# A change to a kernel

A Trainium2 kernel in raw Bass. Each change is traced through the code before it is run; then its result is given, and at the end why.

## The inputs

From the reference program:

~~~python
kernel_name = 'mk_vit_tower_d1_tok_img768_r4_5db87c'
~~~

The reference program's inputs, by name, type and shape:

~~~text
x: float32 [4, 3, 112, 112]
L0_tok_w: float32 [192, 3, 8, 8]
L0_tok_b: float32 [192]
L0_attn_qkv_w: float32 [576, 192]
L0_attn_qkv_b: float32 [576]
L0_attn_out_w: float32 [192, 192]
L0_attn_out_b: float32 [192]
L0_ffn_Wr: float32 [16, 192]
L0_ffn_W1: float32 [16, 192, 768]
L0_ffn_b1: float32 [16, 768]
L0_ffn_W2: float32 [16, 768, 192]
L0_ffn_b2: float32 [16, 192]
~~~

## The kernel

This version passes the check below. Parts that the changes do not touch are left out, as marked.

~~~python
from contextlib import ExitStack
import concourse.bass as bass
from concourse import mybir
F32 = mybir.dt.float32
BF16 = mybir.dt.bfloat16
U32 = mybir.dt.uint32
I32 = mybir.dt.int32
ALU = mybir.AluOpType
ACT = mybir.ActivationFunctionType
AX = mybir.AxisListType.X
P = 128
IMG = 4
TP = 98
NQ = 2 * TP
NT = 2 * IMG
TOK = NT * TP
D = 192
KC = 96
H, HD = 12, 16
PARTS = 3
# ... lines 21 to 27 stand in the diff
NOV = 12
ROW = D + 2
RING = 8
EOG = 4
LAST = NE - 1
W2R = FC * D + FC
HALF = P // 2
PAIRS = FC // 2
W1R = PAIRS * 3 * P
XS_LOADS = ((0, 4), (4, 10), (10, 16))
GATHERED, EARLY = 3, 2
# ... lines 39 to 45 stand in the diff
AWAKE_VALUES = 3
WARM_SCALES = 2
GROUP = 4
PROBS = 2 * GROUP
MAGIC = 12582912.0
BIG = 65536.0
LARGE = 1e30
EPS = 1e-5
BANKS = (5, 6, 7)
FILL_HEAD, FILL_TAIL = 4, 0
C_ID, C_MAGIC, C_EXPERT, C_E128, C_THR, C_TRI16, C_OVC, C_I12, C_LT = 0, 128, 140, 156, 172, 178, 434, 450, 462
C_PICK = C_LT + TP
C_N = C_PICK + H
def schedule():
    order = [(kind, 0, 0) for kind in ("A1", "A2", "A3", "S1", "S2")]
    order += [(kind, 1, 0) for kind in ("A1", "A2", "A3", "S1", "S2")]
    beside = {0: ("A1", 2), 2: ("A2", 2), 4: ("A3", 2), 6: ("S1", 2), 8: ("S2", 2)}
    for s in range(H):
        order.append(("B", 0, s))
# ... lines 65 to 77 stand in the diff
            beside[9], beside[11] = [("L", late)], [("E1", late), ("V", last)]
        done = 0
        for s in range(H):
            order.append(("C", b, s))
            if b + 1 < IMG:
                order += [("B", b + 1, done + i) for i in range(counts[s])]
                done += counts[s]
            order += [(kind, c, 0) for kind, c in beside.get(s, []) if 0 <= c < IMG]
    order += [("E2", late, 0), ("D1", last, 0), ("D2", last, 0), ("Q", late, 0), ("G", late, 0), ("E3", late, 0),
              ("D3", last, 0), ("L", last, 0), ("E1", last, 0), ("E2", last, 0), ("Q", last, 0), ("G", last, 0),
              ("E3", last, 0)]
    return order
def vit_block(nc, xp, wtok, tokb, wqkv, wout, wr, w1, w2, b2, consts, out):
    order = schedule()
    piece, free_from, users = {}, {bank: 0 for bank in BANKS}, {bank: 0 for bank in BANKS}
    for at, (kind, b, _) in enumerate(order):
        if kind in ("B", "C", "L", "G", "Q", "V", "S1", "S2", "R"):
            continue
        for i in range(2 if kind in ("A2", "D1") else 1):
            bank = min(BANKS, key=lambda x: free_from[x])
            if (kind, b) == ("E3", IMG - 1):
                bank = COUNTS_BANK
            assert free_from[bank] <= at + 1
            piece[kind, b, i] = bank, users[bank], len(piece)
            users[bank] += 1
            free_from[bank] = (order.index(("S2", b, 0)) if kind == "A2" else at) + 1
    with ExitStack() as ctx:
        def sb(name, shape, dt=F32):
            return ctx.enter_context(nc.sbuf_tensor(name, shape, dt))
        def sem(name):
            return ctx.enter_context(nc.semaphore(name))
        ps = ctx.enter_context(nc.psum_tensor("ps", [P, 8, 512], F32))
        halves_out = nc.dram_tensor("halves_out", (2 * TOK + (EOG + 1) * CAP, D), F32, kind="Internal").ap()
        slots = nc.dram_tensor("slots", ((NE + NOV) * CAP, ROW), F32, kind="Internal").ap()
        parts_out = nc.dram_tensor("parts_out", (IMG, PARTS, 2 * D, NQ), BF16, kind="Internal").ap()
        con = sb("con", [P, C_N])
        x_sb = sb("x_sb", [TP, 2 * TOK])
        warm = sb("warm", [P, 2])
        xq = sb("xq", [KC, 2, TOK], BF16)
        wt_sb = sb("wt_sb", [KC, 2 * D])
        wtq = sb("wtq", [KC, 2, D], BF16)
        amax = sb("amax", [KC, 2])
# ... lines 120 to 127 left out
        minus = sb("minus", [P, P], BF16)
# ... lines 129 to 135 left out
        xn1 = sb("xn1", [TP, NT, D])
        xnT = sb("xnT", [P, 2, NQ])
        token_room = sb("token_room", [P, TOK])
        pick_room = sb("pick_room", [P, TOK + 2])
        parts = sb("parts", [P, PARTS, TILES * NQ], BF16)
        room = sb("room", [P, 3 * H * NQ])
        qst, kst = (room[:, 3 * H * NQ // 2 * i:3 * H * NQ // 2 * (i + 1)].bitcast(BF16)
# ... lines 143 to 150 stand in the diff
        oT = sb("oT", [P, 2, 3, NQ])
        rec = sb("rec", [TP, 2, H])
        otok = sb("otok", [TP, 2, D])
        oTT = sb("oTT", [P, 2, NQ])
        rows = [sb(f"rows{k}", [TP, NT, ROW]) for k in range(2)]
        base = xn1
        xn2T = sb("xn2T", [P, 2, NQ])
# ... lines 158 to 179 left out
        def view(width):
            taken[0] += width
            return room[:, taken[0] - width:taken[0]]
        xs = view(NE * ROW).rearrange("p (e c) -> p e c", e=NE)
        xsT = view(9 * CAP).rearrange("p (b k n) -> p b k n", b=3, k=3)
        extra_hT = (parts[:, :, :].rearrange("p q n -> p (q n)")[:, 0:2 * FC * CAP].bitcast(F32)
                    .rearrange("p (m n) -> p m n", m=FC))
        xe = view(GATHERED * D).rearrange("p (e d) -> p e d", e=GATHERED)
        eo = view(2 * D).rearrange("p (b d) -> p b d", b=2)
        eog = view((EOG + 1) * D).rearrange("p (b d) -> p b d", b=EOG + 1)
# ... lines 190 to 193 left out
        one_hot, last_id = pick_room[:, 0:TOK], pick_room[:, TOK:TOK + 2]
        split_in = [x_sb[:, 0:NT * D].rearrange("p (t d) -> p t d", t=NT), h]
        extra_cmp = view(NE * NE)[0:TP, :]
        extra_e = view(3 * NE)[0:TP, :].rearrange("p (i e) -> p i e", i=3)
        extra_val = view(2 * NT * NE)[0:TP, :].rearrange("p (i t e) -> p i t e", i=2, t=NT)
        extra_sel = view(2 * NT * NE)[0:TP, :].rearrange("p (k t e) -> p k t e", k=2, t=NT)
        extra_slotf = view(2 * NT)[0:TP, :].rearrange("p (k t) -> p k t", k=2)
        extra_slot = view(2 * NT)[0:TP, :].bitcast(U32).rearrange("p (k t) -> p k t", k=2)
        extra_idf = view(NOV + 1)[0:1, :]
        extra_id = view(NOV + 1)[0:1, :].bitcast(I32)
        ident = con[:, C_ID:C_ID + P]
        con_in, x_in, wt_in, small_in, row_in, pad_in = (sem(n) for n in
            ("con_in", "x_in", "wt_in", "small_in", "row_in", "pad_in"))
        ring_in = [sem(f"ring_in{i}") for i in range(RING)]
        scales_ready, clipped, weights_quantised = sem("scales_ready"), sem("clipped"), sem("weights_quantised")
        dve_link, pool_link = sem("dve_link"), sem("pool_link")
        pool_set = sem("pool_set")
        padded = sem("padded")
        amax_ready, amax_turned, scale_diag, scale_spread, quantised = (sem(n) for n in
            ("amax_ready", "amax_turned", "scale_diag", "scale_spread", "quantised"))
        tok_done, h_ready, xn1_ready = sem("tok_done"), sem("h_ready"), sem("xn1_ready")
        misc_ready = sem("misc_ready")
        bank_read = {bank: sem(f"bank_read{bank}") for bank in BANKS}
        var_ready, rstd_ready = sem("var_ready"), sem("rstd_ready")
# ... lines 218 to 224 stand in the diff
            ("xn2_ready", "lexp_ready", "mask_ready", "slot_ready", "base_ready", "rows_ready"))
        halves_zeroed, scattered = sem("halves_zeroed"), sem("scattered")
        xs_in = [sem(f"xs_in{i}") for i in range(len(XS_LOADS))]
        t_done, xsT_ready, w1_done, gelu_done, w2_done, eo_ready, eog_ready = (sem(n) for n in
            ("t_done", "xsT_ready", "w1_done", "gelu_done", "w2_done", "eo_ready", "eog_ready"))
        added = [sem(f"added{i}") for i in range(EOG)]
        numbered, ids_known, chosen = sem("numbered"), sem("ids_known"), sem("chosen")
        halves_in = [sem(f"halves_in{c}") for c in range(IMG // 2)]
        last_sum, picked, summed, both_ready, out_ready, out_done = (sem(n) for n in
            ("last_sum", "picked", "summed", "both_ready", "out_ready", "out_done"))
        acc_ready, counted, counts_read, extra_known, extra_scattered = (sem(n) for n in
            ("acc_ready", "counted", "counts_read", "extra_known", "extra_scattered"))
        numbers_set, numbers_ready, outside_ready, within_ready, at_slot_ready, early_in = (sem(n) for n in
            ("numbers_set", "numbers_ready", "outside_ready", "within_ready", "at_slot_ready", "early_in"))
        extra_seen, extras_out = sem("extra_seen"), sem("extras_out")
        second_known, second_ready, gates_ready = sem("second_known"), sem("second_ready"), sem("gates_ready")
        extra_in, extra_turned, extra_x, extra_w1, extra_gelu, extra_w2, extra_sum, extra_out, extra_added = (
            sem(n) for n in ("extra_in", "extra_turned", "extra_x", "extra_w1", "extra_gelu", "extra_w2",
                             "extra_sum", "extra_out", "extra_added"))
        def load_of(e):
            return next(i for i, (first, end) in enumerate(XS_LOADS) if first <= e < end)
        block = ctx.enter_context(nc.Block())
        def bank_of(kind, b, i=0):
            return piece[kind, b, i][0]
        def bank_is_free(pe, kind, b, i=0):
            bank, turn, _ = piece[kind, b, i]
            if turn:
                pe.wait_ge(bank_read[bank], turn)
        def prob(n):
            return probs[n // GROUP % 2][:, n % GROUP]
        def computed(eng, kind, b, i=0):
            eng.wait_ge(misc_ready, piece[kind, b, i][2] + 1)
        def read_out(eng, kind, b, i=0):
            bank, turn, _ = piece[kind, b, i]
            eng.wait_ge(bank_read[bank], turn + 1)
        def freed_by(kind, b, i=0):
            return bank_read[piece[kind, b, i][0]]
# ... lines 262 to 267 left out
        def turned_in(bank):
            return ps[:, bank:bank + 2, 0:CAP].rearrange("p h (k n) -> p k h n", k=2)
# ... lines 270 to 277 left out
        def bring_half(eng, k):
# ... lines 279 to 282 left out
            for c in range(0, IMG, 2):
                at = TOK * k + NQ * c
                eng.dma_start(split_in[k][:, 2 * c:2 * c + 4, :],
                              halves_out[at:at + 2 * NQ, :].rearrange("(t p) d -> p t d", p=TP)
                              ).then_inc(halves_in[c // 2], 16)
        def store_out(eng, c):
            eng.wait_ge(out_ready, c + 1)
            eng.dma_start(out[NQ * c:NQ * (c + 1), :].rearrange("(t p) d -> p t d", p=TP),
                          base[:, 2 * c:2 * c + 2, :]).then_inc(out_done, 16)
        @block.sync
        def _(sp):
            sp.dma_start(x_sb[0:KC, :], xp).then_inc(x_in, 16)
# ... lines 295 to 301 left out
            def load_second(e):
                r = e % RING
                sp.dma_start(ring2[:, r, :], w2[e]).then_inc(ring_in[r], 16)
                sp.dma_start(ringb[:, r, :], b2[e:e + 1, :].to_broadcast([P, D])).then_inc(ring_in[r], 16)
# ... lines 306 to 310 left out
            def load_stacks(b):
                for p in range(PARTS):
                    sp.wait_ge(part_stored[p], 16 * (b + 1))
                    for i, stack in ((0, qst), (1, kst)):
# ... lines 315 to 318 left out
            for kind, b, s in order:
                if kind == "S2":
                    store_parts(b)
                if kind == "S2" and b < 3:
                    load_stacks(b)
                if kind == "R":
                    sp.wait_ge(st_done, H * (b - 2))
                    load_stacks(b)
                if kind == "C" and s % 3 == 1:
                    sp.wait_ge(st_done, H * b + s)
# ... lines 329 to 332 left out
                if kind == "E1" and b == 0:
                    sp.dma_start(halves_out[0:2 * TOK, :].rearrange("(t p) d -> p t d", p=TP),
                                 padrow[0:TP, 0, 0:D].unsqueeze(1).to_broadcast([TP, 2 * NT, D])
                                 ).then_inc(halves_zeroed, 16)
            sp.wait_ge(st_done, H * IMG)
# ... lines 338 to 340 left out
            for i, (first, end) in enumerate(XS_LOADS):
                sp.dma_start(xs[:, first:end, :],
                             slots[first * CAP:end * CAP, :].rearrange("(e p) c -> p e c", p=CAP)
# ... lines 344 to 348 left out
            def load_extra(i):
# ... lines 350 to 354 left out
                sp.dma_start(ringb[:, 0, :], b2[bass.ds(e, 1), :].to_broadcast([P, D])).then_inc(extra_in, 16)
# ... lines 356 to 370 left out
        def image(ap, b):
            return ap.rearrange("p (k n) -> p k n", k=2)[:, :, NQ * b:NQ * (b + 1)]
        @block.gpsimd
        def _(pool):
# ... lines 375 to 377 left out
            nc.gpsimd.iota(padrow[:, :, ROW - 1:ROW].bitcast(U32), pattern=[[CAP, EOG + 1], [0, 1]], base=2 * TOK,
                           channel_multiplier=1).then_inc(pool_set, 1)
            pool.wait_ge(pool_link, 1)
            for k in range(2):
                nc.gpsimd.tensor_copy(rows[k][:, :, ROW - 1:ROW].bitcast(U32),
                                      tokid[:, k, :].unsqueeze(2)).then_inc(pool_set, 1)
            nc.gpsimd.memset(vaug[:, :, :, :, HD:32], 1.0).then_inc(pool_set, 1)
# ... lines 385 to 397 stand in the diff
                nc.gpsimd.tensor_tensor(rstd[:, some], var[:, some], power[:, some], ALU.pow).then_inc(rstd_ready, 1)
            pool_links = [2]
            def link(ins):
                pool_links[0] += 1
                ins.then_inc(pool_link, 1)
                pool.wait_ge(pool_link, pool_links[0])
# ... lines 404 to 420 left out
            for kind, b, _ in order:
                if kind == "D3":
# ... lines 423 to 450 left out
            def extra_tile(i):
                pool.wait_ge(extra_out, i + 1)
                pool.sem_inc(extra_seen, 1)
# ... lines 454 to 460 left out
            pool.sem_inc(extras_out, 1)
        def bring_group(act, group):
            act.wait_ge(pv_done, group + 1)
            b = group // 3
            if b >= 2:
                computed(act, "D1", b - 2, 1)
            nc.scalar.copy(oT[:, b % 2, group % 3, :],
                           ps[:, 4, 0:NQ]).then_inc(oT_ready, 1)
        @block.scalar
        def _(act):
            act.dma_start(con[:, :], consts).then_inc(con_in, 16)
            act.wait_ge(pool_link, 2)
            nc.scalar.activation(warm[:, 0:1], padrow[:, 0, 0:1], ACT.Exp)
            act.dma_start(rowb[:, :], tokb.to_broadcast([TP, D])).then_inc(row_in, 16)
            act.wait_ge(pool_set, 1)
            for i in range(EOG):
                act.dma_start(slots[0:NE * CAP, :].rearrange("(t i p) c -> i p t c", i=EOG, p=CAP)[i],
                              padrow[:, i, :].unsqueeze(1).to_broadcast([P, NE // EOG, ROW])).then_inc(pad_in, 16)
            act.dma_start(slots[NE * CAP:(NE + NOV) * CAP, :].rearrange("(t p) c -> p t c", p=CAP),
                          padrow[:, EOG, :].unsqueeze(1).to_broadcast([P, NOV, ROW])).then_inc(pad_in, 16)
# ... lines 481 to 487 stand in the diff
                                     bias=con[0:KC, C_MAGIC:C_MAGIC + 1]).then_inc(quantised, 1)
            def take_parts(b, p):
                for i, (at, width) in enumerate(((0, XW), (XW, YW))):
                    if p == 0:
                        computed(act, "A2", b, i)
                        if b:
# ... lines 494 to 497 left out
                    nc.scalar.copy(parts[:, p, at:at + width],
                                   ps[:, bank_of("A2", b, i), 0:width]).then_inc(part_ready, 1)
                    if p == PARTS - 1:
                        act.wait_ge(part_ready, 2 * PARTS * b + 2 * p + i + 1)
                        act.sem_inc(freed_by("A2", b, i), 1)
            for kind, b, s in order:
                if kind in ("A1", "D2", "E1"):
                    pb = ps[0:KC, bank_of(kind, b), 0:2 * NQ].rearrange("p (k n) -> p k n", k=2)
                    computed(act, kind, b)
                if kind == "A1":
                    if b:
                        computed(act, "A3", b - 1)
                    nc.scalar.copy(xnT[0:KC, :, :], pb).then_inc(freed_by(kind, b), 1)
                if kind in ("A2", "S1", "S2"):
                    take_parts(b, ("A2", "S1", "S2").index(kind))
                if kind == "A3":
                    computed(act, kind, b)
# ... lines 515 to 518 left out
                    nc.scalar.copy(vaug[:, b % 3, :, :, 0:HD],
                                   ps[0:TP, bank_of(kind, b), 0:2 * D].rearrange("p (t h d) -> p t h d", t=2, h=H)
                                   ).then_inc(freed_by(kind, b), 1)
                if kind == "C":
                    n = H * b + s
                    act.wait_ge(st_done, n + 1)
                    if n >= PROBS:
                        act.wait_ge(pv_done, n // GROUP - 1)
                    nc.scalar.activation(prob(n),
                                         ps[0:TP, 2 + n % 2, 0:2 * NQ].rearrange("p (k n) -> p k n", k=2),
# ... lines 529 to 533 left out
                if kind == "D2":
                    if b:
                        read_out(act, "D3", b - 1)
                    nc.scalar.copy(oTT[0:KC, :, :], pb).then_inc(freed_by(kind, b), 1)
                if kind == "E1":
                    if b:
                        read_out(act, "E2", b - 1)
                    nc.scalar.copy(xn2T[0:KC, :, :], pb).then_inc(freed_by(kind, b), 1)
                    nc.scalar.copy(rows[1][:, 2 * b:2 * b + 2, 0:D], rows[0][:, 2 * b:2 * b + 2, 0:D]
                                   ).then_inc(rows_ready, 1)
                if kind == "Q":
                    read_out(act, "E2", b)
# ... lines 546 to 557 left out
            def later_tile(i):
                extra_first(i)
                act.wait_ge(extra_w2, 2 * i + 2)
                nc.scalar.copy(warm[0:1, 1:2], con[0:1, 0:1])
# ... lines 562 to 579 left out
        @block.vector
        def _(dve):
            links = [0]
            def link(ins):
                links[0] += 1
                ins.then_inc(dve_link, 1)
                dve.wait_ge(dve_link, links[0])
# ... lines 587 to 592 stand in the diff
            V.tensor_reduce(amax[:, 1:2], wt_sb[:, :], AX, ALU.max,
                            apply_absolute_value=True).then_inc(amax_ready, 1)
            dve.wait_ge(x_in, 16)
            V.tensor_reduce(amax[:, 0:1], x_sb[0:KC, :], AX, ALU.max,
                            apply_absolute_value=True).then_inc(amax_ready, 1)
            dve.wait_ge(amax_turned, 1)
            link(V.tensor_reduce(qs[:, 0:1], ps[0:2, 5, 0:KC], AX, ALU.max))
            link(V.tensor_scalar(qs[:, 1:2], qs[:, 0:1], 1e-8, 1.0 / 127.0, ALU.max, ALU.mult))
            V.tensor_scalar(qs[:, 2:4], con[0:2, C_ID:C_ID + 2], qs[:, 1:2], None, ALU.mult).then_inc(scale_diag, 1)
            dve.wait_ge(scale_spread, 1)
            link(V.tensor_copy(sc[:, 0:2], ps[:, 5, 256:258]))
            link(V.tensor_tensor(sc[:, 2:3], sc[:, 0:1], sc[:, 1:2], ALU.mult))
# ... lines 605 to 607 left out
            V.tensor_scalar(halves, halves, sc[0:KC, 4:5], 127.0, ALU.mult, ALU.min).then_inc(dve_link, 1)
            links[0] += 1
            for b in range(IMG):
                V.tensor_scalar(image(x_sb[0:KC, :], b), image(x_sb[0:KC, :], b), sc[0:KC, 3:4], 127.0,
                                ALU.mult, ALU.min).then_inc(dve_link, 1)
                links[0] += 1
                if b == 0:
                    dve.wait_ge(dve_link, links[0] - 1)
                    link(V.tensor_scalar(halves, halves, -127.0, MAGIC, ALU.max, ALU.add))
                    V.tensor_scalar(wtq[:, :, :], halves, MAGIC, None, ALU.subtract).then_inc(weights_quantised, 1)
                else:
                    dve.wait_ge(dve_link, links[0])
                V.tensor_scalar(image(x_sb[0:KC, :], b), image(x_sb[0:KC, :], b), -127.0, MAGIC,
                                ALU.max, ALU.add).then_inc(clipped, 1)
            def embed(b):
                dve.wait_ge(tok_done, b + 1)
                V.scalar_tensor_tensor(h[:, 2 * b:2 * b + 2, :],
                                       ps[0:TP, b, 0:2 * D].rearrange("p (t d) -> p t d", t=2), sc[0:TP, 2:3],
                                       rowb[:, :].unsqueeze(1).to_broadcast([TP, 2, D]),
                                       ALU.mult, ALU.add).then_inc(h_ready, 1)
# ... lines 628 to 636 left out
            def normalise(tiles, dst, done):
                for t in tiles:
                    V.tensor_scalar(dst[:, t, 0:D], h[:, t, :], mv[:, t, 0:1], rstd[:, t:t + 1],
                                    ALU.subtract, ALU.mult).then_inc(done, 1)
            def over_experts(ap):
                return ap.unsqueeze(2).to_broadcast([TP, 2, NE])
            def constant(c):
                return con[0:TP, c:c + NE].unsqueeze(1).to_broadcast([TP, 2, NE])
            def choose(b):
                t2 = slice(2 * b, 2 * b + 2)
                logits = ps[0:TP, bank_of("E2", b), 0:2 * NE].rearrange("p (t e) -> p t e", t=2)
# ... lines 648 to 653 left out
                link(V.tensor_tensor(oh[:, :, t2, :],
                                     con[0:TP, C_EXPERT:C_EXPERT + NE].unsqueeze(1).unsqueeze(1)
                                     .to_broadcast([TP, 2, 2, NE]),
                                     best_at[:, :, 0:2].rearrange("p t k -> p k t").unsqueeze(3)
                                     .to_broadcast([TP, 2, 2, NE]), ALU.is_equal))
# ... lines 659 to 661 left out
                V.tensor_tensor(lg[:, :, :], logits, over_experts(best[:, :, 0]),
                                ALU.subtract).then_inc(freed_by("E2", b), 1)
                V.tensor_tensor(second[:, :], best[:, :, 1], best[:, :, 0], ALU.subtract).then_inc(second_known, 1)
                if b >= EARLY:
                    dve.wait_ge(mask_ready, b + 1)
                    V.tensor_scalar(outside[:, b - EARLY, :, :], maskb[:, :, :], -BIG, BIG, ALU.mult,
                                    ALU.add).then_inc(outside_ready, 1)
            def weigh(b):
# ... lines 670 to 672 left out
                link(V.reciprocal(rows[0][:, t2, D:D + 1], lsum[:, :].unsqueeze(2)))
                dve.wait_ge(second_ready, b + 1)
                V.tensor_tensor(rows[1][:, t2, D:D + 1], rows[0][:, t2, D:D + 1], second_exp[:, :].unsqueeze(2),
                                ALU.mult).then_inc(gates_ready, 1)
            def ranks_of(b):
                return ps[0:TP, bank_of("E3", b), 0:2 * NE].rearrange("p (t e) -> p t e", t=2)
# ... lines 679 to 687 left out
            def read_ranks(b):
                t2 = slice(2 * b, 2 * b + 2)
                ranks = ranks_of(b)
                link(V.tensor_scalar(big[:, :, :], ranks, float(CAP), BIG, ALU.is_ge, ALU.mult))
                V.tensor_tensor(rkv[:, t2, :], ranks, constant(C_E128), ALU.add).then_inc(freed_by("E3", b), 1)
            def place(b):
                t2 = slice(2 * b, 2 * b + 2)
                read_out(dve, "E3", b)
                link(V.tensor_tensor(big[:, :, :], big[:, :, :], rkv[:, t2, :], ALU.add))
                for k in range(2):
                    last = V.tensor_tensor(sel[:, k, :, :], oh[:, k, t2, :], big[:, :, :], ALU.mult)
# ... lines 699 to 709 left out
                dve.wait_ge(h_ready, b + 1)
                moments(range(2 * b, 2 * b + 2))
            first_norm(IMG - 1)
            dve.wait_ge(numbers_set, 1)
            V.tensor_copy(slot_no, slot_int).then_inc(numbers_ready, 1)
            for kind, b, i in order:
                if kind == "B":
# ... lines 717 to 737 stand in the diff
                    for j in range(2):
                        computed(dve, kind, b, j)
                        heads = ps[0:TP, bank_of(kind, b, j), 0:3 * P].rearrange("p (h d) -> p h d", d=32)
                        link(V.reciprocal(rec[:, j, :], heads[:, :, HD]))
                        V.tensor_tensor(otok[:, j, :].rearrange("p (h d) -> p h d", h=H), heads[:, :, 0:HD],
                                        rec[:, j, :].unsqueeze(2).to_broadcast([TP, H, HD]),
                                        ALU.mult).then_inc(freed_by(kind, b, j), 1)
                if kind == "D3":
                    computed(dve, kind, b)
                    V.tensor_tensor(h[:, 2 * b:2 * b + 2, :],
                                    ps[0:TP, bank_of(kind, b), 0:2 * D].rearrange("p (t d) -> p t d", t=2),
                                    h[:, 2 * b:2 * b + 2, :], ALU.add).then_inc(freed_by(kind, b), 1)
                    read_out(dve, kind, b)
                    moments(range(2 * b, 2 * b + 2))
                if kind == "L":
# ... lines 753 to 759 left out
                if kind == "E2":
                    computed(dve, kind, b)
# ... lines 762 to 766 left out
                if kind == "E3":
                    computed(dve, kind, b)
# ... lines 769 to 793 left out
            def count_tiles():
                dve.wait_ge(counted, 1)
                V.tensor_tensor(cmp6, ps[0:TP, COUNTS_BANK, 0:NE].unsqueeze(2).to_broadcast([TP, NE, 6]),
                                con[0:TP, C_THR:C_THR + 6].unsqueeze(1).to_broadcast([TP, NE, 6]),
# ... lines 798 to 801 left out
                link(V.tensor_tensor(square, of.unsqueeze(1).to_broadcast([TP, NE, NE]),
                                     con[0:TP, C_TRI16:C_TRI16 + NE * NE].rearrange("p (e f) -> p e f", e=NE),
                                     ALU.mult))
                link(V.tensor_reduce(upto, square, AX, ALU.add))
                link(V.tensor_tensor(start, upto, of, ALU.subtract))
                link(V.scalar_tensor_tensor(start, start, float(CAP), con[0:TP, C_OVC:C_OVC + NE],
                                            ALU.mult, ALU.add))
            def find_extra():
                def all_tiles(ap):
                    return ap.unsqueeze(1).to_broadcast([TP, NT, NE])
                val, small = extra_val[:, 0, :, :], extra_val[:, 1, :, :]
                link(V.tensor_tensor(small, rkv[:, :, :], all_tiles(con[0:TP, C_E128:C_E128 + NE]), ALU.subtract))
                link(V.tensor_scalar(small, small, float(CAP), BIG, ALU.is_lt, ALU.mult))
# ... lines 815 to 838 left out
            def extra_tile(i):
# ... lines 840 to 846 left out
                V.tensor_scalar(eog[:, EOG, :], eo[:, 0, :], xs[:, 0, D:D + 1], None,
                                ALU.mult).then_inc(extra_out, 1)
# ... lines 849 to 851 left out
            def pick_last():
# ... lines 853 to 859 left out
                V.tensor_scalar(one_hot, one_hot, last_id[:, 0:1], xs[:, LAST, D:D + 1],
                                ALU.is_equal, ALU.mult).then_inc(chosen, 1)
# ... lines 862 to 868 left out
            for e in range(LAST):
# ... lines 870 to 883 left out
                V.tensor_scalar(eog[:, e % EOG, :], eo[:, e % 2, :], xs[:, e, D:D + 1], None,
                                ALU.mult).then_inc(eog_ready, 1)
# ... lines 886 to 897 left out
            for c, two in enumerate(pairs):
# ... lines 899 to 902 left out
            for c, two in enumerate(pairs):
# ... lines 904 to 911 left out
        def _(pe):
            mm, tr = nc.tensor.matmul, nc.tensor.transpose
            def stay_awake(count, bank):
                for _ in range(count):
                    mm(ps[:, bank, :], con[:, 0:64].bitcast(BF16), con[:, 0:256].bitcast(BF16), start=True, stop=True)
            def warm_up(columns):
                mm(ps[:, 7, 0:columns], ones[:, :], con[:, 0:columns], start=True, stop=True)
            pe.wait_ge(con_in, 16)
            pe.wait_ge(amax_ready, 2)
            tr(ps[0:2, 5, 0:KC], amax[:, :], ident[0:KC, 0:KC]).then_inc(amax_turned, 1)
            pe.wait_ge(scale_diag, 1)
            mm(ps[:, 5, 256:258], ones[0:2, :], qs[:, 2:4], start=True, stop=True).then_inc(scale_spread, 1)
# ... lines 924 to 926 left out
            for t in range(NT):
                if t % 2 == 0:
                    if t:
                        warm_up(P)
                    pe.wait_ge(quantised, t // 2 + 1)
                for k in range(2):
                    last = mm(ps[0:TP, t // 2, D * (t % 2):D * (t % 2 + 1)], xq[:, k, TP * t:TP * (t + 1)],
                              wtq[:, k, :], start=(k == 0), stop=(k == 1))
                if t % 2:
# ... lines 936 to 942 stand in the diff
                b = GROUP * group // H
                if kt == 0:
                    pe.wait_ge(exp_done, GROUP * (group + 1))
                    if GROUP * group % H == 0:
                        read_out(pe, "A3", b)
                    if group == 0:
# ... lines 949 to 951 left out
                for j in range(GROUP):
                    n = GROUP * group + j
                    last = mm(ps[32 * j:32 * j + 32, 4, 0:NQ], vaug[:, b % 3, kt, n % H, :],
                              prob(n)[:, kt, :], start=(kt == 0), stop=(kt == 1), skip_group_check=True)
                if kt == 1:
                    last.then_inc(pv_done, 1)
            def turned_scores(n):
                b, s = divmod(n, H)
# ... lines 960 to 968 stand in the diff
                    pe.wait_ge(bank_read[bank], users[bank])
                else:
                    pe.wait_ge(oT_ready, IMG * H // GROUP)
                pe.wait_ge(early_in, 16)
                for k in range(2):
                    mm(ps[:, bank, CAP * k:CAP * (k + 1)], xe[:, e, HALF * k:HALF * k + P], ident,
                       start=(k == 0), stop=False, skip_group_check=True)
            def gather_image(b, e):
                pe.wait_ge(at_slot_ready, 2 * (e + 1) if b == EARLY else 2 * (GATHERED + e + 1))
                for i in range(2):
                    for k in range(2):
                        last = mm(ps[:, GATHER_BANKS[e], CAP * k:CAP * (k + 1)],
                                  rows[0][:, 2 * b + i, HALF * k:HALF * k + P],
                                  at_slot[:, 2 * (b - EARLY) + i, CAP * e:CAP * (e + 1)], start=False,
                                  stop=(b == IMG - 1 and i == 1), skip_group_check=True)
                        if b == IMG - 1 and i == 1:
                            last.then_inc(t_done, 1)
            for kind, b, s in order:
                if kind in ("A1", "A3", "N", "D2", "D3", "E1", "E2", "E3"):
                    bank_is_free(pe, kind, b)
                    bank = bank_of(kind, b)
                if kind == "A1":
                    for t in range(2):
                        pe.wait_ge(xn1_ready, 2 * b + t + 1)
                        for k in range(2):
                            last = tr(ps[0:KC, bank, NQ * k + TP * t:NQ * k + TP * (t + 1)],
                                      xn1[:, 2 * b + t, KC * k:KC * (k + 1)], ident[0:TP, 0:TP])
                    last.then_inc(misc_ready, 1)
                if kind == "A2":
                    read_out(pe, "A1", b)
                    for i, tiles in ((0, (0, 1)), (1, (2,))):
                        bank_is_free(pe, kind, b, i)
                        for n, tile in enumerate(tiles):
                            for k in range(2):
                                last = mm(ps[:, bank_of(kind, b, i), NQ * n:NQ * (n + 1)],
                                          wqkv_sb[:, k, P * tile:P * (tile + 1)], xnT[:, k, :],
                                          start=(n == 0 and k == 0), stop=False, skip_group_check=True)
                        last.then_inc(misc_ready, 1)
                if kind in ("S1", "S2"):
                    p = ("S1", "S2").index(kind)
                    for i, (at, width) in enumerate(((0, XW), (XW, YW))):
                        pe.wait_ge(part_ready, 2 * PARTS * b + 2 * p + i + 1)
                        mm(ps[:, bank_of("A2", b, i), 0:width], minus[:, :], parts[:, p, at:at + width],
                           start=False, stop=(p == 1), skip_group_check=True).then_inc(rest_ready, 1)
                if kind == "A3":
                    for t in range(2):
                        for k in range(2):
                            last = mm(ps[0:TP, bank, D * t:D * (t + 1)], xnT[:, k, TP * t:TP * (t + 1)],
                                      wqkv_sb[:, k, 2 * D:3 * D], start=(k == 0), stop=(k == 1))
                    last.then_inc(misc_ready, 1)
                if kind == "B":
                    n = H * b + s
                    if s == 0:
# ... lines 1022 to 1055 stand in the diff
                    stay_awake(AWAKE_VALUES, FILL_TAIL)
                    values(IMG * H // GROUP - 1, 0)
                    values(IMG * H // GROUP - 1, 1)
                if kind == "D1":
                    for t in range(2):
                        bank_is_free(pe, kind, b, t)
                    for r in range(3):
                        pe.wait_ge(oT_ready, 3 * b + r + 1)
                        for t in range(2):
                            last = tr(ps[0:TP, bank_of(kind, b, t), P * r:P * (r + 1)],
                                      oT[:, b % 2, r, TP * t:TP * (t + 1)], ident)
                            if r == 2:
                                last.then_inc(misc_ready, 1)
                if kind == "D2":
                    for t in range(2):
                        read_out(pe, "D1", b, t)
                        for k in range(2):
                            last = tr(ps[0:KC, bank, NQ * k + TP * t:NQ * k + TP * (t + 1)],
                                      otok[:, t, KC * k:KC * (k + 1)], ident[0:TP, 0:TP])
                    last.then_inc(misc_ready, 1)
                if kind == "D3":
                    read_out(pe, "D2", b)
                    for t in range(2):
                        for k in range(2):
                            last = mm(ps[0:TP, bank, D * t:D * (t + 1)], oTT[:, k, TP * t:TP * (t + 1)],
                                      wo_sb[:, k, :], start=(k == 0), stop=(k == 1))
                    last.then_inc(misc_ready, 1)
                if kind == "E1":
                    for t in range(2):
                        pe.wait_ge(xn2_ready, 2 * b + t + 1)
                        for k in range(2):
                            last = tr(ps[0:KC, bank, NQ * k + TP * t:NQ * k + TP * (t + 1)],
                                      rows[0][:, 2 * b + t, KC * k:KC * (k + 1)], ident[0:TP, 0:TP])
                    last.then_inc(misc_ready, 1)
                if kind == "E2":
                    read_out(pe, "E1", b)
                    for t in range(2):
                        for k in range(2):
                            last = mm(ps[0:TP, bank, NE * t:NE * (t + 1)], xn2T[:, k, TP * t:TP * (t + 1)],
                                      wr_sb[:, k, :], start=(k == 0), stop=(k == 1))
                    last.then_inc(misc_ready, 1)
                if (kind, b) == ("D3", IMG - 1):
                    gather_early(0)
                stay_awake(AWAKE.get((kind, b), 0), FILL_HEAD if kind in ("A1", "A3", "S2") else FILL_TAIL)
                if (kind, b) == ("E2", IMG - 1):
                    gather_image(EARLY, 0)
                if kind == "E3":
# ... lines 1103 to 1105 left out
                    mm(ps[0:TP, bank, 0:NE], ltb[:, :], maskb[:, 0, :], start=True, stop=False)
                    mm(ps[0:TP, bank, 0:NE], onesb[:, :], acc[:, b, :], start=False, stop=True)
                    mm(ps[0:TP, bank, NE:2 * NE], ltb[:, :], maskb[:, 1, :], start=True, stop=False)
                    mm(ps[0:TP, bank, NE:2 * NE], onesb[:, :], maskb[:, 0, :], start=False, stop=False)
                    mm(ps[0:TP, bank, NE:2 * NE], onesb[:, :], acc[:, b, :], start=False,
                       stop=True).then_inc(misc_ready, 1)
            def count():
                pe.wait_ge(acc_ready, IMG)
                pe.wait_ge(bank_read[COUNTS_BANK], users[COUNTS_BANK])
                mm(ps[0:TP, COUNTS_BANK, 0:NE], onesb[:, :], acc[:, IMG, :], start=True, stop=True).then_inc(counted, 1)
            upper_lower = slice(0, HALF), slice(HALF, P)
            def turn(e, bank, done):
                for k in range(2):
                    for half, rows in enumerate(upper_lower):
                        last = tr(ps[:, bank + half, HALF * k:HALF * (k + 1)], xs[rows, e, HALF * k:HALF * k + P],
                                  ident[rows, rows])
# ... lines 1122 to 1138 left out
            def second(out_halves, hidden, r, m, done):
                for out_half, rows in zip(out_halves, upper_lower):
                    last = mm(out_half, hidden[rows, m, :], ring2[rows, r, D * m:D * (m + 1)],
# ... lines 1142 to 1144 left out
            def turn_extra(i):
                pe.wait_ge(extra_in, 64 * i + 64)
                for k in range(2):
                    last = tr(ps[:, 2, CAP * k:CAP * (k + 1)], xs[:, 0, HALF * k:HALF * k + P], ident)
# ... lines 1149 to 1207 left out
            for t in range(NT):
                last = mm(ps[0:TP, t // 2, D * (t % 2):D * (t % 2 + 1)], one_hot[:, TP * t:TP * (t + 1)],
                          eo[:, LAST % 2, :], start=True, stop=True)
                if t % 2:
                    last.then_inc(picked, 1)
def constants():
    import numpy as np
    c = np.zeros((P, C_N), np.float32)
    p = np.arange(P)
    c[:, C_ID:C_ID + P] = np.eye(P)
# ... lines 1218 to 1225 stand in the diff
    c[:, C_OVC:C_OVC + NE] = (NE - 1) * CAP - CAP * e
    c[:, C_I12:C_I12 + NOV] = np.arange(NOV)
    c[:, C_LT:C_LT + TP] = p[:, None] < np.arange(TP)[None, :]
    return c
def kernel(**inputs):
    import numpy as np
    import concourse.bacc as bacc
    from concourse import mybir as mb
    from concourse.bass_utils import run_bass_kernel_spmd as run
    a = {k: np.asarray(v) for k, v in inputs.items()}
    def chunks(m):
        return m.reshape(2, KC, m.shape[1]).transpose(1, 0, 2)
    def padded(m, bias=0.0):
        rows = np.zeros((P, 2, m.shape[1]), np.float32)
        rows[0:KC] = chunks(m)
        rows[KC, 0] = bias
# ... lines 1242 to 1244 left out
    upper = np.stack([thirds[0, 0], thirds[1, 0], thirds[2, 0]], axis=3)
    lower = np.stack([thirds[1, 1], thirds[2, 1], thirds[0, 1]], axis=3)
    w1 = np.concatenate([upper, lower], axis=1).reshape(NE, P, W1R)
    w2 = a["L0_ffn_W2"].reshape(NE, FC, P, D).transpose(0, 2, 1, 3).reshape(NE, P, FC * D)
    b1 = a["L0_ffn_b1"].reshape(NE, FC, P).transpose(0, 2, 1)
    order = np.arange(3 * D)
    order[:2 * D] = order[:2 * D].reshape(2, H, HD).transpose(0, 2, 1).reshape(-1)
    qkv_w, qkv_b = a["L0_attn_qkv_w"][order], a["L0_attn_qkv_b"][order]
    data = {
        "xp": chunks(x).reshape(KC, 2 * TOK),
        "wtok": chunks(a["L0_tok_w"].reshape(D, D).T).reshape(KC, 2 * D),
        "tokb": a["L0_tok_b"].reshape(1, D),
        "wqkv": padded(qkv_w.T, qkv_b),
        "wout": padded(a["L0_attn_out_w"].T, a["L0_attn_out_b"]),
        "wr": padded(a["L0_ffn_Wr"].T),
        "w1": w1,
        "w2": np.concatenate([w2, b1], axis=2),
# ... lines 1262 to 1266 left out
    for name, v in data.items():
        v = np.ascontiguousarray(v)
        arrays[name] = v
        args.append(nc.dram_tensor(name, v.shape, mb.dt.from_np(v.dtype), kind="ExternalInput").ap())
    args.append(nc.dram_tensor("out", (TOK, D), mb.dt.float32, kind="ExternalOutput").ap())
    vit_block(nc, *args)
    r = run(nc, [arrays], core_ids=[0])
    return r.results[0]["out"][:TOK].reshape(IMG, NQ, D)
~~~

## The check

Each version is built for the chip and then run in the instruction-level simulator with its race detector on. The run must end, and the outputs must be finite and agree with the reference within bounds. A version can fail by a data race, a semaphore race, a deadlock, NaN or inf, wrong values, a read of memory that it has not written, or a refusal by the build. The simulator fills memory that was never written with NaN and refuses most reads of bytes that still belong to an earlier tile. The race detector takes semaphore waits and drains, with what follows from them, as order. Queue order serves between TensorE's matmuls and transposes, except in the row-tile case below; on another engine it does not order a compute instruction's write after an earlier compute instruction's read, whatever the distance. It also counts as data races, when nothing orders them, two engines on one PSUM bank and 32-partition quadrant, reads included; two matmuls from different row tiles of one tiling mode into one bank and quadrant; and two Pool instructions in which different Q7 cores both read or both write the same 16 partitions, the cores being counted from each operand's start partition. A wait on an engine's compute instruction covers its earlier compute instructions. Most reads of SBUF or PSUM bytes last written under another tensor's name are refused, padding included.

## Change 1, to the kernel above

~~~diff
--- before.py
+++ after.py
@@ -21,7 +21,8 @@
 STACK = (((0, 1, 2), (3, 4), (5,)), ((0, 3, 5), (1, 4), (2,)))
 TILES = 3
 XW, YW = 2 * NQ, NQ
-LOW = 32
+MXW = 32
+HEAD_PIECES = ((0, 4), (4, 12))
 NE, FF = 16, 768
 FC = FF // P
 CAP = P
@@ -39,7 +40,7 @@
 GATHER_BANKS = (4, 6, 7)
 COUNTS_BANK = 5
 AWAKE = {("A1", 0): 2, ("A3", 1): 4, ("S2", 1): 6,
-         ("N", 0): 3, ("N", 1): 3, ("N", 2): 3, ("N", 3): 3,
+         ("N", 0): 3,
          ("D1", 3): 3, ("D2", 3): 1, ("D3", 3): 6, ("E1", 3): 1}
 AWAKE_TOKENS = 6
 AWAKE_GATHER = 2
@@ -65,13 +66,13 @@
         if s in beside:
             order.append((*beside[s], 0))
     order.append(("N", 0, 0))
-    counts = (2, 1, 1, 1, 1, 1, 1, 1, 1, 1, 1, 0)
+    counts = (2, 2, 1, 1, 1, 1, 1, 1, 1, 1, 0, 0)
     last, late = IMG - 1, IMG - 2
     for b in range(IMG):
         beside = {0: [("E1", b - 2)], 2: [("E2", b - 2), ("Q", b - 2)], 3: [("G", b - 2)], 4: [("D1", b - 1)], 5: [("E3", b - 2)],
-                  6: [("D2", b - 1)], 8: [("D3", b - 1)], 11: [("N", b + 1), ("L", b - 1)]}
+                  6: [("D2", b - 1)], 8: [("D3", b - 1)], 10: [("N", b + 1)], 11: [("L", b - 1)]}
         if b == 0:
-            beside = {1: [("A1", 3)], 3: [("A2", 3)], 5: [("S1", 3)], 7: [("S2", 3)], 11: [("N", 1), ("R", 3)]}
+            beside = {1: [("A1", 3)], 3: [("A2", 3)], 5: [("S1", 3)], 7: [("S2", 3)], 10: [("N", 1)], 11: [("R", 3)]}
         if b == 1:
             beside[3] = [("A3", 3)]
         if b == IMG - 1:
@@ -143,8 +144,10 @@
                     .rearrange("p (b h n) -> p b h n", b=3, h=H) for i in range(2))
         vaug = sb("vaug", [TP, 3, 2, H, 32])
         mx = sb("mx", [TP, 2, H])
-        mxp = sb("mxp", [P, 2, NQ], BF16)
-        pick = pick_room[:, 0:H * TP // 2].bitcast(BF16).rearrange("p (h n) -> p h n", h=H)
+        mx_parts = sb("mx_parts", [TP, 2, MXW], BF16)
+        minus_mx = sb("minus_mx", [P, NQ], BF16)
+        kst_keys = (room[KC:P, 3 * H * NQ // 2:3 * H * NQ]
+                    .rearrange("p (b h n) -> p b h n", b=3, h=H))
         prob_more = sb("prob_more", [TP, GROUP * 2 * NQ])
         probs = [half.rearrange("p (b k n) -> p b k n", b=GROUP, k=2)
                  for half in (x_sb[:, 0:GROUP * 2 * NQ], prob_more[:, :])]
@@ -218,7 +221,8 @@
         part_ready, rest_ready, stack_in = sem("part_ready"), sem("rest_ready"), sem("stack_in")
         part_stored = [sem(f"part_stored{p}") for p in range(PARTS)]
         vaug_ready, minus_ready, ltb_ready, copied = (sem(n) for n in ("vaug_ready", "minus_ready", "ltb_ready", "copied"))
-        mxp_ready, pick_ready, rows_zeroed = sem("mxp_ready"), sem("pick_ready"), sem("rows_zeroed")
+        mx_split, minus_ready_mx, mrow_ready, keys_set = (sem(n) for n in
+            ("mx_split", "minus_ready_mx", "mrow_ready", "keys_set"))
         s_done, mx_ready = sem("s_done"), sem("mx_ready")
         st_done, exp_done, pv_done, oT_ready = (sem(n) for n in ("st_done", "exp_done", "pv_done", "oT_ready"))
         xn2_ready, lexp_ready, mask_ready, slot_ready, base_ready, rows_ready = (sem(n) for n in
@@ -385,13 +389,14 @@
             nc.gpsimd.memset(power[:, :], -0.5).then_inc(pool_set, 1)
             nc.gpsimd.iota(slot_int, pattern=[[1, CAP]], base=0, channel_multiplier=0).then_inc(numbers_set, 1)
             pool.wait_ge(pool_set, 5)
-            nc.gpsimd.memset(mxp[:, :, :], 0.0).then_inc(padded, 1)
-            pool.wait_ge(padded, 1)
+            pool.wait_ge(numbers_set, 1)
             for pad in (xnT, oTT, xn2T):
                 nc.gpsimd.memset(pad[KC:P, :, :], 1.0).then_inc(padded, 1)
-            pool.wait_ge(padded, 4)
-            nc.gpsimd.memset(room[KC:P, :], 0.0).then_inc(rows_zeroed, 1)
-            pool.wait_ge(rows_zeroed, 1)
+            pool.wait_ge(padded, 3)
+            pool.wait_ge(con_in, 16)
+            nc.gpsimd.tensor_copy(kst_keys, con[KC:P, C_PICK:C_PICK + H].unsqueeze(1).unsqueeze(3)
+                                  .to_broadcast([P - KC, 3, H, NQ // 2])).then_inc(keys_set, 1)
+            pool.wait_ge(keys_set, 1)
             def root(tiles, count):
                 pool.wait_ge(var_ready, count)
                 some = slice(tiles[0], tiles[-1] + 1)
@@ -481,7 +486,6 @@
             act.wait_ge(con_in, 16)
             nc.scalar.copy(ltb[:, :], con[0:TP, C_LT:C_LT + TP]).then_inc(ltb_ready, 1)
             nc.scalar.activation(minus[:, :], ident, ACT.Copy, scale=-1.0).then_inc(minus_ready, 1)
-            nc.scalar.copy(pick, con[:, C_PICK:C_PICK + H].unsqueeze(2).to_broadcast([P, H, TP])).then_inc(pick_ready, 1)
             for b in range(IMG):
                 act.wait_ge(clipped, b + 1)
                 nc.scalar.activation(xq[:, :, NQ * b:NQ * (b + 1)], image(x_sb[0:KC, :], b), ACT.Identity,
@@ -587,6 +591,7 @@
             V = nc.vector
             link(V.memset(ones[:, :], 1.0))
             link(V.memset(acc[:, 0, :], 0.0))
+            link(V.memset(mx_parts[:, :, :], 0.0))
             link(V.memset(onesb[:, :], 1.0))
             dve.wait_ge(con_in, 16)
             dve.wait_ge(wt_in, 16)
@@ -717,21 +722,28 @@
                     n = H * b + i
                     dve.wait_ge(s_done, n + 1)
                     if i == 0 and b:
-                        read_out(dve, "N", b - 1)
+                        dve.wait_ge(mx_split, b)
                     V.tensor_reduce(mx[:, i // 6, 2 * (i % 6):2 * (i % 6) + 2],
                                     ps[0:TP, n % 2, 0:2 * NQ].rearrange("p (h n) -> p h n", h=2),
                                     AX, ALU.max).then_inc(mx_ready, 1)
                 if kind == "N":
+                    dve.wait_ge(mx_ready, H * (b + 1))
+                    if b:
+                        computed(dve, kind, b - 1)
+                    link(V.tensor_copy(mx_parts[:, :, 0:H], mx[:, :, :]))
+                    V.tensor_tensor(mx_parts[:, :, H:2 * H], mx[:, :, :], mx_parts[:, :, 0:H],
+                                    ALU.subtract).then_inc(mx_split, 1)
                     computed(dve, kind, b)
-                    if b >= 2:
-                        dve.wait_ge(st_done, H * (b - 1))
-                    maxima = ps[0:H, bank_of(kind, b), 0:NQ]
-                    V.tensor_scalar(mxp[0:H, b % 2, :], maxima, -1.0, None, ALU.mult).then_inc(mxp_ready, 1)
-                    dve.wait_ge(mxp_ready, 2 * b + 1)
-                    V.scalar_tensor_tensor(mxp[LOW:LOW + H, b % 2, :], maxima, -1.0, mxp[0:H, b % 2, :], ALU.mult,
-                                           ALU.subtract).then_inc(mxp_ready, 1)
-                    dve.wait_ge(mxp_ready, 2 * b + 2)
-                    dve.sem_inc(freed_by(kind, b), 1)
+                    if b:
+                        dve.wait_ge(mrow_ready, len(HEAD_PIECES) * b)
+                    if b >= 3:
+                        dve.wait_ge(st_done, H * (b - 2))
+                    V.tensor_copy(minus_mx[KC:P, :], ps[KC:P, bank_of(kind, b), 0:NQ]).then_inc(freed_by(kind, b), 1)
+                    read_out(dve, kind, b)
+                    for begin, end in HEAD_PIECES:
+                        V.tensor_copy(qst[KC:P, b % 3, begin:end, :],
+                                      minus_mx[KC:P, :].unsqueeze(1).to_broadcast([P - KC, end - begin, NQ])
+                                      ).then_inc(mrow_ready, 1)
                 if kind == "D1":
                     if b:
                         read_out(dve, "D2", b - 1)
@@ -936,7 +948,7 @@
                     last.then_inc(tok_done, 1)
             stay_awake(AWAKE_TOKENS, FILL_HEAD)
             pe.wait_ge(small_in, 48)
-            pe.wait_ge(padded, 4)
+            pe.wait_ge(padded, 3)
             pe.wait_ge(minus_ready, 1)
             pe.wait_ge(ltb_ready, 1)
             def values(group, kt):
@@ -960,9 +972,9 @@
                 if n >= 2:
                     pe.wait_ge(exp_done, n - 1)
                 for kt in range(2):
-                    mm(ps[0:TP, 2 + n % 2, NQ * kt:NQ * (kt + 1)],
-                       kst[:, b % 3, s, TP * kt:TP * (kt + 1)], qst[:, b % 3, s, :],
-                       start=(kt == 0), stop=False, skip_group_check=True)
+                    last = mm(ps[0:TP, 2 + n % 2, NQ * kt:NQ * (kt + 1)],
+                              kst[:, b % 3, s, TP * kt:TP * (kt + 1)], qst[:, b % 3, s, :], start=True, stop=True)
+                last.then_inc(st_done, 1)
             def gather_early(e):
                 bank = GATHER_BANKS[e]
                 if bank in BANKS:
@@ -1022,34 +1034,28 @@
                         pe.wait_ge(stack_in, 16 * 12 * (b + 1))
                     if n == 0:
                         pe.wait_ge(h_ready, IMG)
-                        pe.wait_ge(rows_zeroed, 1)
                     if n >= 2:
                         pe.wait_ge(mx_ready, n - 1)
                     qt = s // 6
                     for j in range(2):
                         hd = 2 * (s % 6) + j
-                        last = mm(ps[0:TP, n % 2, NQ * j:NQ * (j + 1)], qst[:, b % 3, hd, TP * qt:TP * (qt + 1)],
-                                  kst[:, b % 3, hd, :], start=True, stop=True)
+                        last = mm(ps[0:TP, n % 2, NQ * j:NQ * (j + 1)], qst[0:KC, b % 3, hd, TP * qt:TP * (qt + 1)],
+                                  kst[0:KC, b % 3, hd, :], start=True, stop=True)
                     last.then_inc(s_done, 1)
                 if kind == "N":
-                    turned_scores(H * b)
-                    pe.wait_ge(mx_ready, H * (b + 1))
+                    pe.wait_ge(mx_split, b + 1)
                     for t in range(2):
-                        last = tr(ps[0:H, bank, TP * t:TP * (t + 1)], mx[:, t, :], ident[0:TP, 0:TP])
+                        last = mm(ps[KC:P, bank, TP * t:TP * (t + 1)], mx_parts[:, t, :], minus[0:TP, 0:TP],
+                                  start=True, stop=True)
                     last.then_inc(misc_ready, 1)
-                    turned_scores(H * b + 1)
                 if kind == "C":
                     n = H * b + s
-                    if s == 0:
-                        pe.wait_ge(mxp_ready, 2 * b + 2)
                     if n == 0:
-                        pe.wait_ge(pick_ready, 1)
-                    if s >= 2:
-                        turned_scores(n)
-                    last = mm(ps[0:TP, 2 + n % 2, 0:2 * NQ].rearrange("p (k n) -> p k n", k=2), pick[:, s, :],
-                              mxp[:, b % 2, :].unsqueeze(1).to_broadcast([P, 2, NQ]),
-                              start=False, stop=True, skip_group_check=True)
-                    last.then_inc(st_done, 1)
+                        pe.wait_ge(keys_set, 1)
+                    for i, (begin, end) in enumerate(HEAD_PIECES):
+                        if s == begin:
+                            pe.wait_ge(mrow_ready, len(HEAD_PIECES) * b + i + 1)
+                    turned_scores(n)
                     if n >= GROUP and n % GROUP in (1, 2):
                         values(n // GROUP - 1, n % GROUP - 1)
                 if kind == "V":
@@ -1218,8 +1224,9 @@
     c[:, C_MAGIC] = -MAGIC
     e = np.arange(NE)
     c[:, C_EXPERT:C_EXPERT + NE] = e
+    two_ones = np.array([0x3F803F80], np.uint32).view(np.float32)[0]
     for h in range(H):
-        c[(h, LOW + h), C_PICK + h] = 1.0
+        c[(KC + h, KC + H + h), C_PICK + h] = two_ones
     c[:, C_E128:C_E128 + NE] = CAP * e
     c[:, C_THR:C_THR + 6] = CAP * np.arange(1, 7)
     c[:, C_TRI16:C_TRI16 + NE * NE] = (e[None, :] <= e[:, None]).reshape(-1)
~~~

### Trace

1. The hunks, in order.
- `LOW` goes; `MXW = 32` and `HEAD_PIECES = ((0, 4), (4, 12))` come.
- Among the N stages, `AWAKE` keeps filler matmuls for `("N", 0)` only.
- `counts` becomes (2, 2, 1, …, 1, 0, 0); N moves from C step 11 to step 10.
- `mxp` and `pick` go; `mx_parts` [98, 2, 32] bf16, `minus_mx` [128, 196] bf16 and the fp32 view `kst_keys` on `room[96:128]` come.
- Semaphores `mx_split`, `minus_ready_mx`, `mrow_ready`, `keys_set` replace three.
- Pool: no `mxp` memset, no `room` memset; a copy into `kst_keys`; `padded` reaches 3.
- ACT: the `pick` copy goes.
- DVE: memset of `mx_parts`; a new N stage writing `mx_parts`, `minus_mx`, `qst[96:128]`.
- PE: waits `padded` 3; `turned_scores` increments `st_done`; B reads rows 0:96 only; N is a matmul into `ps[96:128]`; C waits on `keys_set` and `mrow_ready`.
- Constants: `C_PICK` holds two bf16 ones at rows 96+h and 108+h.

2. Schedule. The sum of `counts` is 2+2+8 = 12. After C(b,9) the count done is 4+8 = 12, so all B of image b+1 precede N(b+1), which follows C(b,10). DVE's `wait_ge(mx_ready, H * (b + 1))` is met by reductions earlier in its own stream. Does the bank assertion `free_from[bank] <= at + 1` hold? For b = 0, A2(3) holds two banks until S2(3) at step 7, and N(1) comes at step 10. Every piece that is not `A2` frees its bank at `at + 1`. The assertion holds.

3. Values. N computes `mx_parts[:, t, :].T @ minus[0:98, 0:98]`, shape [32, 98]: rows 96..107 hold −hi, rows 108..119 −lo, rows 120..127 zero from the memset columns 24:32. Both operands are bf16, and the products by −1 copy back to bf16 exactly. `kst_keys` covers columns 3528:7056 of `room`, the kst half; (b, h, n) is 3×12×98 fp32 words, each two bf16 ones. For head h, rows 96+h and 108+h are 1 and the rest 0, so the 128-row contraction adds −hi[h,q] − lo[h,q]. The index h of `mx[:, t, h]` is `2 * (i % 6) + j`, equal to `hd`, and t is `qt`, matching columns `TP * t`. All stacks of kst and slot b%3 of qst get rows 96:128 under the name `room`. The arithmetic agrees with the old version.

4. `mx` and `mx_parts`. The B reduction of image b waits `mx_split >= b`, carried by the subtract of N(b−1), the last reader of `mx`; the linked copy precedes it. Rewriting `mx_parts` at N(b) waits `computed(dve, kind, b - 1)`, the PE read of N(b−1). The PE waits `mx_split >= b + 1`. The subtract takes two SBUF inputs both starting at partition 0. Each edge has its wait.

5. `minus_mx`. At b = 1 the write waits `mrow_ready >= 2`, both broadcast copies of N(0); at b = 3 it waits 6. The copies read after `read_out`, which waits on the increment of the write. Closed by those two lines.

6. `qst[96:128, b % 3]`. Slot 0 is rewritten at b = 3; `st_done >= 12` covers all turned scores of image 0. PE C(b,0) waits `mrow_ready >= 2b+1` (heads 0:4), C(b,4) waits 2b+2 (heads 4:12). Both increments come from DVE in order. B matmuls of image b now read rows 0:96 only, so they do not meet the write. The destination rows of `load_stacks` are left out; the removed memset of rows 96:128 and `qst[0:KC]` indicate 0:96.

7. Cycles. PE N(1) waits `mx_split >= 2`; DVE needs `mx_ready >= 24` from B matmuls issued earlier on PE. DVE N(3) waits `st_done >= 12`, long past. DVE also waits on PE N(b), which needs `bank_is_free` from earlier pieces and `mx_split >= b + 1`, incremented by DVE's subtract before that wait. No cycle forms.

8. PSUM score banks. `turned_scores(n)` waits `exp_done >= n - 1` before rewriting bank 2 + n%2. Both matmuls use `start=True` on disjoint columns 0:196 and 196:392. The Trainium skill, PSUM — Partial Sum Buffer, states that `first_mm` clears bits and not data, so the first half survives. ACT waits `st_done >= n + 1`, carried by the last matmul; `st_done` still totals 48.

9. Row tiles. The N matmuls contract 98 rows from partition 0, B matmuls 96 rows from partition 0; all start at row 0. The output start 96 is a column tile position of 32 partitions, the form `values` uses with j = 3. The two N matmuls share one tile position. DVE alone reads that bank, after `computed`. The removed N fillers touched bank 0 (`FILL_TAIL`); removing them drops no wait.

10. Pool neighbours. The order is now: memset `power` (`pool_set`), iota `slot_int` (`numbers_set`), wait `pool_set >= 5`, wait `numbers_set >= 1`, three memsets on partitions 96:128. Counted from the operand start, core 0 writes partitions 96..111 in the memsets, whereas core 6 writes them in a 128-partition instruction. The new wait on `numbers_set` orders the iota before them, and `pool_set >= 5` the others. The three memsets use the same cores among themselves. The `kst_keys` copy follows `padded >= 3`; it reads `con[96:128]` with core 0 on 96..111. Earlier Pool readers of those partitions are ordered by the same waits, and `keys_set >= 1` orders it before `root`, which reads partitions 0:98. The Trainium skill, GPSIMD Engine Reference, warns that consecutive Pool instructions are no barrier; here a wait stands on each side.

11. Aliases of `room`. `slot_int`, `slot_no` and `at_slot` are declared in lines left out. If they were views of `room`, rows 96:128 would be overwritten; the old memset of `room[KC:P, :]` after the iota stood on the same rows, and q/k loads cover all of `room`, so an early view there cannot hold live data. Later views (`xs`, `xe`) are loaded after `st_done >= 48`, which SP waits on. That wait covers PE reads; the last DVE write to `qst` precedes them through `mrow_ready`. Do later views read rows 96:128 unwritten? All three slots of both halves are written: kst by Pool, qst by N(0..2). The whole region is initialised, though not with zeros.

12. Removed waits. `rows_zeroed` went with the memset: B no longer reads those rows. The Pool `root` reads `power`, ordered by `pool_set >= 5`. `pick_room` is now first written in `pick_last`, partly left out; the printed line reads `one_hot` and `last_id`, and the old `pick` covered only 588 of 786 columns, so their writers lie in the omitted lines. The `C` wait on `mx_ready` in old N is replaced through `mx_split`. The DVE memset adds one link, counted by `links`.

13. Legality and space. `mx_parts` adds 128 bytes and `minus_mx` 392, while `mxp` frees 784. The Pool copy touches SBUF only, fp32 to fp32; 0x3F803F80 is a normal value near 1.002 and survives. Its four-dimensional broadcast source starts at partition 96 with 32 partitions. The stationary `mx_parts[:, t, :]` is [98, 32], fully written.

14. Weighing. No certain fault was found. The residual risks are the builder's handling of the matmul into `ps[96:128]` and omitted lines around `room`. The riskiest new access is the DVE write to `qst[KC:P, b % 3]` at b = 3, closed by `dve.wait_ge(st_done, H * (b - 2))` and, toward the reader, by the `mrow_ready` waits. The forecast is a pass.

Verdict before the run: it passes the check (chance of passing: 77 in 100).

### Result

The version passed the check. It also gave the right result on a Trainium2 chip.

## Why change 1 passed

A near version failed with a data race:

~~~text
RaceCondition: Serialization hazard (Pool instruction with Q7 core 6 writing SBUF partitions 96-111 then Pool instruction with Q7 core 0 writing SBUF partitions 96-111): the earlier instruction is Pool instruction #13 and engine Pool is only synchronized with Pool instructions through #12 when the current instruction issues; two Q7 cores both reading, or both writing, the same 16 SBUF partitions at the same time can corrupt data and hang the Pool engine (seen on trn2 hardware). Make the Pool engine wait for the earlier instruction's completion before it issues the current one.
Earlier instruction:
[cut]
~~~

From that version to this one:

~~~diff
--- before.py
+++ after.py
@@ -390,4 +390,5 @@
             nc.gpsimd.iota(slot_int, pattern=[[1, CAP]], base=0, channel_multiplier=0).then_inc(numbers_set, 1)
             pool.wait_ge(pool_set, 5)
+            pool.wait_ge(numbers_set, 1)
             for pad in (xnT, oTT, xn2T):
                 nc.gpsimd.memset(pad[KC:P, :, :], 1.0).then_inc(padded, 1)
~~~

The weak place is the Pool prologue. The old kernel had the 128-partition memset of `mxp` followed by `pool.wait_ge(padded, 1)`; the check's rule that a wait on an engine's compute instruction covers its earlier compute instructions also ordered the iota into `slot_int` before the memsets on `pad[KC:P, :, :]`. The change removes both lines. `pool.wait_ge(pool_set, 5)` covers only instructions up to the `power` memset, and the iota comes after it.

The added `pool.wait_ge(numbers_set, 1)` restores the order. Without it the near version fails on the rule in the message: two Q7 cores writing the same 16 partitions with no wait between them. The pair is likely the iota as #13 (core 6 owns partitions 96-111, since 96/16 = 6) and the `xnT` memset, which starts at partition 96, so its core 0 writes 96-111. The tensors differ; the rule goes by partitions.

The Trainium skill, GPSIMD Engine Reference, agrees that consecutive Pool instructions are no barrier. The near version on a chip: not run.

The trace in hindsight. Step 10 decided it: it counted core 0 against core 6 on partitions 96..111 and named `numbers_set` as ordering the iota. Step 14 then ranked the `qst[KC:P, b % 3]` write as riskiest rather than this wait.

Step 9 stands: the two N matmuls share row 0 and column 96. Step 11 is too wide in "q/k loads cover all of `room`": as step 6 infers, the loads take rows 0:96, since a load over rows 96:128 would overwrite `kst_keys`; those rows are written by Pool and DVE. Step 12 misnames "The `C` wait on `mx_ready`": that wait stood in the N branch of PE, though `mx_split` does replace it. Neither slip touches the verdict.

Left-out lines: step 6 (rows written by `load_stacks`), step 10 (shape of `slot_int`), step 11 (aliases of `room`), step 12 (`pick_last` writers). The pass and the chip run settle these, and the matmul into `ps[KC:P, ...]`.

To carry over. When a Pool instruction and its wait are removed in raw Bass, list which earlier Pool instructions that wait also covered, and check that one still stands before the next Pool instruction starting at another partition, such as 96.
